# A change to a kernel

A Trainium2 kernel in Tile for eight cores. Each change is traced through the code before it is run; then its result is given, and at the end why.

## The inputs

From the reference program:

~~~python
kernel_name = 'mk_prb_d1_jaxref_r8_249ffe'
~~~

The reference program's inputs, by name, type and shape, before any split over the cores:

~~~text
L0_attn_u: bfloat16 [2, 2048, 128]
L0_attn_in_proj_w: bfloat16 [642, 128]
L0_attn_conv_w: bfloat16 [384, 1, 4]
L0_attn_conv_b: bfloat16 [384]
L0_attn_dt_bias: bfloat16 [2]
L0_attn_A_log: bfloat16 [2]
L0_attn_D_param: bfloat16 [2]
L0_attn_norm_w: bfloat16 [256]
L0_attn_out_proj_w: bfloat16 [128, 256]
L0_ffn_gate_w: bfloat16 [8, 128]
L0_ffn_w1: bfloat16 [8, 341, 128]
L0_ffn_w2: bfloat16 [8, 341, 128]
L0_ffn_w3: bfloat16 [8, 128, 341]
~~~

## The kernel

This version passes the check below.

~~~python
import contextlib
import numpy as np
import concourse.bass as bass
from concourse import mybir
BF = mybir.dt.bfloat16
F32 = mybir.dt.float32
ACT = mybir.ActivationFunctionType
ALU = mybir.AluOpType
ALL = ("core_a", "core_b", "hbm")
GROUPS = [list(range(8))]
M3 = (113, 113, 115)
CAP = 64
BUFS = {"m": 1, "h": 4, "acc0": 1, "acc1": 1, "acc2": 1}
def input_shard_spec():
    return {
        "L0_ffn_w1": (ALL, None, None),
        "L0_ffn_w2": (ALL, None, None),
        "L0_ffn_w3": (ALL, None, None),
    }
def core_table():
    t = np.zeros((8, 128, 8), np.float32)
    for r in range(8):
        j = r % 4
        t[r, :, 0] = 1.0 if j > 0 else 0.0
        t[r, :, 1] = 1.0 if j > 0 else 0.0
        t[r, :, 2] = 1.0 if j > 1 else 0.0
        t[r, :, 3] = 1.0 if j > 2 else 0.0
        t[r, :, 4] = 1.0 - t[r, :, 2]
        t[r, :, 5] = 1.0 - t[r, :, 3]
    return t
def kernel(tc, ins, outs):
    nc = tc.nc
    pe, dve, act, pool, sp = nc.tensor, nc.vector, nc.scalar, nc.gpsimd, nc.sync
    u = ins["L0_attn_u"].rearrange("b l d -> (b l) d")
    ins = {k: (v[tuple(slice(None) for _ in v.shape)]) for k, v in ins.items()}
    win = ins["L0_attn_in_proj_w"]
    pid = nc.partition_id()
    table = nc.inline_tensor(core_table(), name="core_table")
    AP = bass.AP
    with (
        tc.sbuf_pool(name="sb", bufs=1) as sb,
        tc.sbuf_pool(name="rot", bufs=3) as rot,
        tc.psum_pool(name="ps", bufs=1) as ps,
        contextlib.ExitStack() as stack,
    ):
        walls = [sb.tile([128, 8, 2 * m + 128], BF, name=f"wall{j}") for j, m in enumerate(M3)]
        sall = sb.tile([128, 8, 130], BF, name="sall")
        bigs = [sb.tile([128, 8, 256], BF, name=f"big{h}") for h in range(2)]
        cc = stack.enter_context(tc.collective(replica_groups=GROUPS, shared_outs=[t[:] for t in (*walls, sall, *bigs)], sems=6))
        ET = mybir.EngineType
        stack.enter_context(tc.manual_schedule(engines={ET.Activation, ET.Pool, ET.PE, ET.DVE, ET.SP}))
        incs = []
        def send(k, dst, src):
            incs.append(cc.remote_dma_broadcast_einops(dst[:], src, remote_sem=cc.sems[k], repeat="R p f -> S p R f"))
        def arrived(k, dst):
            cc.wait_inc(cc.sems[k], incs[k], acquire=[dst[:]])
        def bank(name, tag="m"):
            return ps.tile([128, 512], F32, name=name, tag=tag, bufs=BUFS[tag])
        def bankb(name, tag="m"):
            return ps.tile([128, 1024], BF, name=name, tag=tag, bufs=BUFS[tag])
        def bcast_row(ap1d, n):
            return ap1d.unsqueeze(0).broadcast_to([128, n])
        alog = sb.tile([128, 2], BF, name="alog")
        act.dma_start(out=alog[:], in_=bcast_row(ins["L0_attn_A_log"], 2))
        wx = sb.tile([128, 3, 128], BF, name="wx")
        act.dma_start(out=wx[:], in_=win[256:640, :].rearrange("(p j) c -> p j c", j=3))
        us = sb.tile([128, 5, 128], BF, name="us")
        pool.memset(us[:, 4, :], 0.0)
        dg = sb.tile([10, 128], BF, name="dg")
        pool.dma_start(out=dg[2:10, :], in_=ins["L0_ffn_gate_w"][:, :])
        pool.dma_start(out=dg[0:2, :], in_=win[640:642, :])
        dtb = sb.tile([128, 2], BF, name="dtb")
        act.dma_start(out=dtb[:], in_=bcast_row(ins["L0_attn_dt_bias"], 2))
        onesb = sb.tile([128, 512], BF, name="onesb")
        dve.memset(onesb[:], 1.0)
        sp.dma_start(out=us[:, 0:4, :].rearrange("p (h j) c -> p h (j c)", h=2), in_=u[bass.ds(pid * 512, 512), :].rearrange("(h p j) c -> p h (j c)", h=2, j=2))
        sp.dma_start(out=us[0:3, 4, :], in_=u[bass.ds(((pid + 7) % 8) * 512 + 509, 3), :])
        wz = sb.tile([128, 2, 128], BF, name="wz")
        w1n = sb.tile([115, 3, 128], BF, name="w1n")
        w2n = sb.tile([115, 3, 128], BF, name="w2n")
        w3n = sb.tile([128, 341], BF, name="w3n")
        for dst, src in ((w1n, ins["L0_ffn_w1"]), (w2n, ins["L0_ffn_w2"])):
            win3 = AP(tensor=src.tensor, offset=src.offset, ap=[[128, 115], [113 * 128, 3], [1, 128]])
            sp.dma_start(out=dst[:], in_=win3)
        sp.dma_start(out=w3n[:], in_=ins["L0_ffn_w3"][0, :, :])
        tab = sb.tile([128, 8], F32, name="tab")
        sp.dma_start(out=tab[:], in_=table[bass.ds(pid, 1), :, :].rearrange("o p k -> p (o k)"))
        cw = sb.tile([128, 384, 4], BF, name="cw")
        sp.dma_start(out=cw[:].rearrange("p o k -> p (o k)"), in_=ins["L0_attn_conv_w"].rearrange("o a k -> (o a k)").unsqueeze(0).broadcast_to([128, 1536]))
        nw = sb.tile([128, 2], BF, name="nw")
        sp.dma_start(out=nw[:], in_=ins["L0_attn_norm_w"].rearrange("(h p) -> p h", p=128))
        dpar = sb.tile([128, 2], BF, name="dpar")
        sp.dma_start(out=dpar[:], in_=bcast_row(ins["L0_attn_D_param"], 2))
        wo = sb.tile([128, 256], BF, name="wo")
        sp.dma_start(out=wo[:], in_=ins["L0_attn_out_proj_w"][:, :])
        cbr = sb.tile([128, 384], BF, name="cbr")
        dve.memset(cbr[:], 0.0)
        sp.dma_start(out=cbr[0:1, :], in_=ins["L0_attn_conv_b"].unsqueeze(0))
        sp.dma_start(out=wz[:], in_=win[0:256, :].rearrange("(p j) c -> p j c", j=2))
        cbc = sb.tile([128, 1], BF, name="cbc")
        for h in range(2):
            sp.dma_start(out=cbc[h * 64:(h + 1) * 64, :], in_=ins["L0_attn_conv_b"][320:384].unsqueeze(1))
        onesf = sb.tile([128, 128], F32, name="onesf")
        dve.memset(onesf[:], 1.0)
        epst = sb.tile([128, 1], F32, name="epst")
        dve.memset(epst[:], 1e-5)
        identb = sb.tile([128, 128], BF, name="identb")
        pool.affine_select(out=identb[:], in_=onesb[:, 0:128], pattern=[[1, 128]], compare_op=ALU.is_equal, fill=0.0, base=0, channel_multiplier=-1)
        identf = sb.tile([128, 128], F32, name="identf")
        pool.affine_select(out=identf[:], in_=onesf[:], pattern=[[1, 128]], compare_op=ALU.is_equal, fill=0.0, base=0, channel_multiplier=-1)
        upf = sb.tile([128, 128], F32, name="upf")
        pool.affine_select(out=upf[:], in_=onesf[:], pattern=[[1, 128]], compare_op=ALU.is_ge, fill=0.0, base=0, channel_multiplier=-1)
        wss = [sb.tile([128, 2 * m + 128], BF, name=f"ws{j}") for j, m in enumerate(M3)]
        for j, m in enumerate(M3):
            pool.memset(wss[j][96:128, 2 * m:2 * m + 128], 0.0)
        upb = sb.tile([128, 128], BF, name="upb")
        pool.affine_select(out=upb[:], in_=onesb[:, 0:128], pattern=[[1, 128]], compare_op=ALU.is_ge, fill=0.0, base=0, channel_multiplier=-1)
        iob = sb.tile([128, 128, 8], BF, name="iob")
        pool.iota(iob[:], pattern=[[1, 128], [0, 8]], base=1, channel_multiplier=0, allow_small_or_imprecise_dtypes=True)
        iota = sb.tile([128, 8], F32, name="iota")
        pool.iota(iota[:], pattern=[[1, 8]], base=0, channel_multiplier=0, allow_small_or_imprecise_dtypes=True)
        def warmup(n, tag="acc0"):
            warm = bank("warm", tag)
            for _ in range(n):
                pe.matmul(warm[:], lhsT=onesb[:, 0:128], rhs=onesb[:], start=True, stop=True)
        warmup(7)
        aneg = sb.tile([128, 2], F32, name="aneg")
        act.activation(out=aneg[:], in_=alog[:], func=ACT.Exp)
        wxT = sb.tile([128, 384], BF, name="wxT")
        wT = sb.tile([128, 4, 384], BF, name="wT")
        pwx = bankb("pwx", "h")
        ptd = bankb("ptd", "acc1")
        dgT = sb.tile([128, 10], BF, name="dgT")
        ptu = bankb("ptu")
        for i in range(4):
            pe.transpose(ptu[:, i * 128:(i + 1) * 128], us[:, i, :], identb[:])
        for j in range(3):
            pe.transpose(pwx[:, j * 128:(j + 1) * 128], wx[:, j, :], identb[:])
        uT = sb.tile([128, 512], BF, name="uT")
        unused = sb.tile([128, 1], F32, name="unused")
        act.activation(out=unused[:], in_=epst[:], func=ACT.Sqrt)
        dve.tensor_scalar(out=aneg[:], in0=aneg[:], scalar1=-1.0, scalar2=None, op0=ALU.mult)
        st6 = sb.tile([128, 5, 6], F32, name="st6")
        mv = sb.tile([128, 5, 2], F32, name="mv")
        for i in range(5):
            dve.bn_stats(st6[:, i, :], us[:, i, :])
        for i in range(5):
            dve.bn_aggr(mv[:, i, :], st6[:, i, :])
        rstd = sb.tile([128, 5], F32, name="rstd")
        pe.transpose(ptd[:, 0:10], dg[:, :], identb[0:10, 0:10])
        act.copy(uT[:], ptu[:, 0:512])
        act.copy(dgT[:], ptd[:, 0:10])
        act.activation(out=rstd[:], in_=mv[:, :, 1], func=ACT.Sqrt, bias=epst[:])
        act.activation(out=unused[:], in_=epst[:], func=ACT.Softplus)
        act.copy(wxT[:].rearrange("c (p j) -> c j p", j=3), pwx[:, 0:384].rearrange("c (j p) -> c j p", j=3))
        def expert_T(j):
            m = M3[j]
            pt = ps.tile([128, 384], BF, name=f"ptf{j}", tag=("m", "h", "acc0")[j], bufs=BUFS[("m", "h", "acc0")[j]])
            pe.transpose(pt[:, 0:m], w1n[0:m, j, :], identb[0:m, 0:m])
            pe.transpose(pt[:, 128:128 + m], w2n[0:m, j, :], identb[0:m, 0:m])
            pe.transpose(pt[0:m, 256:384], w3n[:, j * 113:j * 113 + m], identb[:])
            src = pt[:, 0:256].rearrange("p (a b) -> p a b", a=2)[:, :, 0:m]
            act.copy(wss[j][:, 0:2 * m].rearrange("p (a b) -> p a b", a=2), src)
            act.copy(wss[j][0:m, 2 * m:2 * m + 128], pt[0:m, 256:384])
        dve.reciprocal(out=rstd[:], in_=rstd[:])
        pg = bank("pg", "acc1")
        pgv = pg[:, 0:40].rearrange("p (i e) -> p i e", i=4)
        for i in range(4):
            pe.matmul(pgv[:, i, :], lhsT=uT[:, i * 128:(i + 1) * 128], rhs=dgT[:], start=True, stop=True)
        pe.matmul(pg[:, 40:50], lhsT=onesb[:, 0:128], rhs=dgT[:], start=True, stop=True)
        lg = sb.tile([128, 4, 10], F32, name="lg")
        dve.tensor_tensor(out=lg[:], in0=pg[:, 40:50].unsqueeze(1).broadcast_to([128, 4, 10]), in1=mv[:, 0:4, 0].unsqueeze(2).broadcast_to([128, 4, 10]), op=ALU.mult)
        dve.tensor_tensor(out=lg[:], in0=pgv, in1=lg[:], op=ALU.subtract)
        dve.tensor_tensor(out=lg[:], in0=lg[:], in1=rstd[:, 0:4].unsqueeze(2).broadcast_to([128, 4, 10]), op=ALU.mult)
        dtl = sb.tile([128, 2, 4], F32, name="dtl")
        dve.tensor_tensor(out=dtl[:], in0=lg[:, :, 0:2].rearrange("p i h -> p h i"), in1=dtb[:].unsqueeze(2).broadcast_to([128, 2, 4]), op=ALU.add)
        dt = sb.tile([128, 2, 4], F32, name="dt")
        act.activation(out=dt[:], in_=dtl[:], func=ACT.Softplus)
        expert_T(0)
        expert_T(1)
        expert_T(2)
        act.activation(out=unused[:], in_=epst[:], func=ACT.Exp)
        dve.tensor_tensor(out=rstd[:, 4:5], in0=rstd[:, 4:5], in1=tab[:, 0:1], op=ALU.mult)
        xn = sb.tile([128, 5, 128], BF, name="xn")
        def normed(*chunks):
            for i in chunks:
                dve.tensor_scalar(out=xn[:, i, :], in0=us[:, i, :], scalar1=mv[:, i, 0:1], scalar2=rstd[:, i:i + 1], op0=ALU.subtract, op1=ALU.mult)
        normed(4, 0, 1)
        dtA = sb.tile([128, 2, 4], F32, name="dtA")
        dve.tensor_tensor(out=dtA[:], in0=dt[:], in1=aneg[:].unsqueeze(2).broadcast_to([128, 2, 4]), op=ALU.mult)
        normed(2, 3)
        nw16 = sb.tile([128, 2], F32, name="nw16")
        pool.tensor_scalar(out=nw16[:], in0=nw[:], scalar1=16.0, scalar2=None, op0=ALU.mult)
        for k in range(4):
            pool.tensor_tensor(out=wT[:, k, :], in0=wxT[:], in1=cw[:, :, k], op=ALU.mult)
            if k:
                send(k - 1, walls[k - 1], wss[k - 1][:])
        DM = sb.tile([128, 2, 4, 128], BF, name="DM")
        for h in range(2):
            pool.tensor_tensor(out=DM[:, h], in0=upf[:].unsqueeze(1).broadcast_to([128, 4, 128]), in1=dt[:, h, :].unsqueeze(2).broadcast_to([128, 4, 128]), op=ALU.mult)
        cbf = sb.tile([128, 1], F32, name="cbf")
        pool.tensor_copy(cbf[:], cbc[:])
        c2w = sb.tile([128, 4, 2, 64], BF, name="c2w")
        for a in range(2):
            pool.tensor_copy(c2w[:, :, a, :], wT[:, :, 320:384])
        warmup(4, "acc2")
        pcum = bank("pcum", "acc1")
        pe.matmul(pcum[:, 0:8], lhsT=upf[:], rhs=dtA[:].rearrange("p h i -> p (h i)"), start=True, stop=True)
        cum = sb.tile([128, 2, 4], F32, name="cum")
        dve.tensor_copy(cum[:], pcum[:, 0:8].rearrange("p (h i) -> p h i", h=2))
        prs = [bank("pr"), bank("pr", "h")]
        def rows(h):
            for i in range(4):
                pe.matmul(prs[h][:, i * 128:(i + 1) * 128], lhsT=cum[:, h, i:i + 1].broadcast_to([128, 128]), rhs=identf[:], start=True, stop=True)
        ptx = bankb("ptx", "acc2")
        pe.transpose(ptx[:, 512:516], xn[0:4, 4, :], identb[0:4, 0:4])
        for i in range(4):
            pe.transpose(ptx[:, i * 128:(i + 1) * 128], xn[:, i, :], identb[:])
        rows(0)
        rows(1)
        xT = sb.tile([128, 516], BF, name="xT")
        act.copy(xT[:, 1:4], ptx[:, 512:515])
        for h in range(2):
            act.copy(xT[:, 4 + h * 256:260 + h * 256].rearrange("c (p j) -> c j p", j=2), ptx[:, h * 256:(h + 1) * 256].rearrange("c (j p) -> c j p", j=2))
        pxs = {}
        def conv_xb(i):
            px = pxs[i] = bank("px", "h" if i < 3 else "acc0")
            for k in range(4):
                pe.matmul(px[:, 0:320], lhsT=xT[:, i * 128 + k + 1:i * 128 + k + 129], rhs=wT[:, k, 0:320], start=(k == 0), stop=False)
            pe.matmul(px[:, 0:320], lhsT=onesb[:, 0:128], rhs=cbr[:, 0:320], start=False, stop=True)
        m8 = sb.tile([128, 4, 8], F32, name="m8")
        for i in range(4):
            dve.max(out=m8[:, i, :], in_=lg[:, i, 2:10])
        ed = sb.tile([128, 4], F32, name="ed")
        dve.tensor_tensor(out=ed[:], in0=m8[:, :, 1], in1=m8[:, :, 0], op=ALU.subtract)
        ix = sb.tile([128, 4, 8], mybir.dt.uint32, name="ix")
        for i in range(4):
            dve.max_index(out=ix[:, i, :], in_max=m8[:, i, :], in_values=lg[:, i, 2:10])
        ixf = sb.tile([128, 4, 2], F32, name="ixf")
        dve.tensor_copy(ixf[:], ix[:, :, 0:2])
        oh = sb.tile([128, 2, 4, 8], F32, name="oh")
        for k in range(2):
            dve.tensor_tensor(out=oh[:, k], in0=iota[:].unsqueeze(1).broadcast_to([128, 4, 8]), in1=ixf[:, :, k].unsqueeze(2).broadcast_to([128, 4, 8]), op=ALU.is_equal)
        mask = sb.tile([128, 32], BF, name="mask")
        dve.tensor_tensor(out=mask[:].rearrange("p (i e) -> p i e", i=4), in0=oh[:, 0], in1=oh[:, 1], op=ALU.add)
        pm = sb.tile([128, 4, 8], BF, name="pm")
        ovi = sb.tile([1, 1], mybir.dt.int32, name="ovi")
        def positions():
            pos = bank("pos", "acc1")
            pe.matmul(pos[:, 0:32], lhsT=upb[:], rhs=mask[:], start=True, stop=True)
            pe.matmul(pos[:, 32:64], lhsT=onesb[:, 0:128], rhs=mask[:], start=True, stop=True)
            dve.tensor_tensor(out=pm[:].rearrange("p i e -> p (i e)"), in0=pos[:, 0:32], in1=mask[:], op=ALU.mult)
            dve.tensor_reduce(out=ovi[:], in_=pos[0:1, 32:64], axis=mybir.AxisListType.X, op=ALU.max)
        P = [sb.tile([128, 2, CAP, 8], BF, name=f"P{h}") for h in range(2)]
        Pw = [sb.tile([128, 2, CAP, 8], BF, name=f"Pw{h}") for h in range(2)]
        PT = [sb.tile([128, 8, 128], BF, name=f"PT{h}") for h in range(2)]
        xg = [sb.tile([128, 2, 512], BF, name=f"xg{h}") for h in range(2)]
        def select(hf, base=0):
            for jj in range(2):
                dve.tensor_tensor(out=P[hf][:, jj], in0=iob[:, base:base + CAP, :], in1=pm[:, 2 * hf + jj, :].unsqueeze(1).broadcast_to([128, CAP, 8]), op=ALU.is_equal)
        def gather(hf, g, copy, tag="m"):
            px = bank("pgx", tag)
            pv = px[:].rearrange("c (e j s) -> c e j s", e=4, j=2)
            for jj in range(2):
                pe.matmul(pv[:, :, jj, :], lhsT=xn[:, 2 * hf + jj, :], rhs=P[hf][:, jj, :, 4 * g:4 * g + 4].rearrange("p s e -> p e s"), start=True, stop=True)
            copy(xg[hf][:, g, :], px[:])
        def weigh(hf, eng):
            for jj in range(2):
                eng.tensor_tensor(out=Pw[hf][:, jj], in0=P[hf][:, jj], in1=route[:, 2 * hf + jj, :].unsqueeze(1).broadcast_to([128, CAP, 8]), op=ALU.mult)
        def turn(hf, tag="h"):
            pt = bankb("ptp", tag)
            for e in range(8):
                pe.transpose(pt[:, e * 128:(e + 1) * 128], Pw[hf][:, :, :, e].rearrange("p j s -> p (j s)"), identb[:])
            act.copy(PT[hf][:].rearrange("p e t -> p (e t)"), pt[:])
        L = sb.tile([128, 2, 4, 128], BF, name="L")
        Ld = sb.tile([128, 2, 4, 128], BF, name="Ld")
        Ec = sb.tile([128, 4, 128], F32, name="Ec")
        for h in range(2):
            prv = prs[h][:].rearrange("p (i t) -> p i t", i=4)
            ag = rot.tile([128, 4, 128], F32, name="ag", tag="ag", bufs=2)
            dve.tensor_tensor(out=ag[:], in0=prv, in1=cum[:, h, :].unsqueeze(2).broadcast_to([128, 4, 128]), op=ALU.subtract)
            act.activation(out=Ec[h * 64:(h + 1) * 64], in_=prv[h * 64:(h + 1) * 64], func=ACT.Exp)
            act.activation(out=L[:, h], in_=ag[:], func=ACT.Exp)
        positions()
        ptz = bankb("ptz", "acc1")
        for h in range(2):
            pe.transpose(ptz[:, 256 + h * 128:384 + h * 128], wo[:, h * 128:(h + 1) * 128], identb[:])
        for j in range(2):
            pe.transpose(ptz[:, j * 128:(j + 1) * 128], wz[:, j, :], identb[:])
        wzT = sb.tile([128, 256], BF, name="wzT")
        woT = sb.tile([128, 2, 128], BF, name="woT")
        select(0)
        act.activation(out=ed[:], in_=ed[:], func=ACT.Exp)
        for h in range(2):
            dve.tensor_scalar(out=L[:, h], in0=L[:, h], scalar1=1.0, scalar2=None, op0=ALU.min)
        conv_xb(0)
        conv_xb(1)
        gather(0, 0, dve.tensor_copy)
        gather(0, 1, dve.tensor_copy, "h")
        tw = sb.tile([128, 2, 4], F32, name="tw")
        dve.tensor_scalar(out=tw[:, 1], in0=ed[:], scalar1=1.0, scalar2=None, op0=ALU.add)
        dve.reciprocal(out=tw[:, 0], in_=tw[:, 1])
        dve.tensor_tensor(out=tw[:, 1], in0=ed[:], in1=tw[:, 0], op=ALU.mult)
        for k in range(2):
            dve.tensor_tensor(out=oh[:, k], in0=oh[:, k], in1=tw[:, k].unsqueeze(2).broadcast_to([128, 4, 8]), op=ALU.mult)
        route = sb.tile([128, 4, 8], BF, name="route")
        dve.tensor_tensor(out=route[:], in0=oh[:, 0], in1=oh[:, 1], op=ALU.add)
        conv_xb(2)
        conv_xb(3)
        for j in range(3):
            arrived(j, walls[j])
        xB = sb.tile([128, 4, 320], BF, name="xB")
        for i in range(4):
            act.activation(out=xB[:, i, :], in_=pxs[i][:, 0:320], func=ACT.Silu)
        C2 = sb.tile([128, 512], BF, name="C2")
        def conv_c():
            pc = bank("pc", "acc2")
            for k in range(4):
                pe.matmul(pc[:], lhsT=c2w[:, k].rearrange("p a b -> p (a b)"), rhs=xT[:, k + 1:k + 513], start=(k == 0), stop=(k == 3))
            act.activation(out=C2[:], in_=pc[:], func=ACT.Silu, bias=cbf[:])
        sz = sb.tile([128, 2, 512], BF, name="sz")
        def gate_z(h, tag="m"):
            pz = bank("pz", tag)
            pe.matmul(pz[:], lhsT=wzT[:, h * 128:(h + 1) * 128], rhs=xT[:, 4:516], start=True, stop=True)
            act.activation(out=sz[:, h, :], in_=pz[:], func=ACT.Silu)
        units = [(hf, g, j) for hf in range(2) for g in range(2) for j in range(3)]
        youts = [ps.tile([128, 2, 128], F32, name=f"yout{jj}", tag=f"acc{jj + 1}", bufs=1) for jj in range(2)]
        live = {}
        ys = {}
        def first(n, tag="h"):
            hf, g, j = units[n]
            m, wv = M3[j], walls[j]
            p1 = bank("p1", tag)
            for e in range(4):
                pe.matmul(p1[0:m, e * 128:(e + 1) * 128], lhsT=wv[:, 4 * g + e, 0:m], rhs=xg[hf][:, g, e * 128:(e + 1) * 128], start=True, stop=True)
            s1 = rot.tile([128, 512], BF, name="s1", tag="s1" + tag, bufs=BUFS[tag] + 2)
            act.activation(out=s1[0:m, :], in_=p1[0:m, :], func=ACT.Silu)
            live[n] = s1
        def second(n, tag="h"):
            hf, g, j = units[n]
            m, wv = M3[j], walls[j]
            p2 = bank("p2", tag)
            for e in range(4):
                pe.matmul(p2[0:m, e * 128:(e + 1) * 128], lhsT=wv[:, 4 * g + e, m:2 * m], rhs=xg[hf][:, g, e * 128:(e + 1) * 128], start=True, stop=True)
            a = rot.tile([128, 512], BF, name="a", tag="a" + tag, bufs=BUFS[tag])
            dve.tensor_tensor(out=a[0:m, :], in0=live[n][0:m, :], in1=p2[0:m, :], op=ALU.mult)
            live[n] = a
        def third(n):
            hf, g, j = units[n]
            m, wv = M3[j], walls[j]
            if j == 0:
                ys[hf, g] = bank("y", "acc0")
            y, a = ys[hf, g], live.pop(n)
            for e in range(4):
                pe.matmul(y[:, e * 128:(e + 1) * 128], lhsT=a[0:m, e * 128:(e + 1) * 128], rhs=wv[0:m, 4 * g + e, 2 * m:2 * m + 128],
                          start=(j == 0 and e == 0), stop=(j == 2), skip_group_check=True)
        def keep(hf, g, copy, tag="ysb", bufs=4):
            ysb = rot.tile([128, 512], BF, name="ysb", tag=tag, bufs=bufs)
            copy(ysb[:], ys[hf, g][:])
            ys[hf, g] = ysb
        def add_input():
            for hf in range(2):
                for jj in range(2):
                    pe.matmul(youts[jj][:, hf, :], lhsT=identb[:], rhs=us[:, 2 * hf + jj, :], start=(hf == 0), stop=False, skip_group_check=True)
        def combine(hf, g):
            ysb = ys.pop((hf, g))
            for e in range(4):
                for jj in range(2):
                    r = slice(jj * 64, (jj + 1) * 64)
                    pe.matmul(youts[jj][:, hf, :], lhsT=PT[hf][r, 4 * g + e, :], rhs=ysb[r, e * 128:(e + 1) * 128],
                              start=False, stop=True, skip_group_check=True)
        def spill(hf):
            select(hf, CAP)
            weigh(hf, pool)
            turn(hf, "m")
            for g in range(2):
                gather(hf, g, act.copy)
                for j in range(3):
                    n = units.index((hf, g, j))
                    first(n, "m")
                    second(n, "m")
                    third(n)
                keep(hf, g, act.copy, "ysm", 1)
                combine(hf, g)
        o = outs[0].rearrange("b l d -> (b l) d").rearrange("(r h p j) c -> h p r (j c)", r=8, h=2, j=2)
        def finish_half(hf):
            res = sb.tile([128, 2, 128], BF, name=f"res{hf}")
            for jj in range(2):
                i = 2 * hf + jj
                dve.scalar_tensor_tensor(out=res[:, jj, :], in0=pms[:, i * 128:(i + 1) * 128], scalar=rr[:, i:i + 1], in1=youts[jj][:, hf, :], op0=ALU.mult, op1=ALU.add)
            send(4 + hf, bigs[hf], res[:].rearrange("p j c -> p (j c)"))
        def store_half(hf):
            arrived(4 + hf, bigs[hf])
            for q in range(2):
                sp.dma_start(out=o[hf][:, 4 * q:4 * q + 4, :], in_=bigs[hf][:, 4 * q:4 * q + 4, :])
        BT = sb.tile([64, 512], BF, name="BT")
        Bw = sb.tile([128, 4, 2, 64], BF, name="Bw")
        Mt = sb.tile([128, 2, 4, 128], BF, name="Mt")
        R = sb.tile([128, 3, 128], F32, name="R")
        pay = sb.tile([128, 130], BF, name="pay")
        pp = sb.tile([128, 4], F32, name="pp")
        S4 = sb.tile([128, 512], F32, name="S4")
        G = sb.tile([128, 4, 128], BF, name="G")
        st = sb.tile([128, 4, 128], BF, name="st")
        CE = sb.tile([128, 512], BF, name="CE")
        sel = sb.tile([128, 3, 128], BF, name="sel")
        selD = sb.tile([128, 3, 2], BF, name="selD")
        cf = sb.tile([128, 2], F32, name="cf")
        sin = sb.tile([128, 128], F32, name="sin")
        yg = sb.tile([128, 2, 512], BF, name="yg")
        sq = sb.tile([128, 2, 512], BF, name="sq")
        rr = sb.tile([128, 4], F32, name="rr")
        rsx = sb.tile([128, 4], F32, name="rsx")
        rsg = sb.tile([128, 4], mybir.dt.int32, name="rsg")
        rst = sb.tile([128, 4], F32, name="rst")
        pms = sb.tile([128, 512], F32, name="pms")
        held = {}
        def bt():
            ptb = bankb("ptb", "h")
            for i in range(4):
                pe.transpose(ptb[0:64, i * 128:(i + 1) * 128], xB[:, i, 256:320], identb[:])
            act.copy(BT[:], ptb[0:64, 0:512])
        def weighted_b():
            for h in range(2):
                dve.tensor_tensor(out=Bw[:, :, h, :], in0=xB[:, :, 256:320], in1=Ld[:, h, :, 127].unsqueeze(2).broadcast_to([128, 4, 64]), op=ALU.mult)
        def decays():
            dve.memset(pp[:, 0:1], 1.0)
            dve.tensor_copy(pp[:, 1:2], Ec[:, 0, 127:128])
            for i in range(1, 3):
                dve.tensor_tensor(out=pp[:, i + 1:i + 2], in0=pp[:, i:i + 1], in1=Ec[:, i, 127:128], op=ALU.mult)
            dve.tensor_tensor(out=pay[:, 128:130].bitcast(F32), in0=pp[:, 3:4], in1=Ec[:, 3, 127:128], op=ALU.mult)
        def state_products():
            psS = bank("psS")
            for i in range(4):
                for h in range(2):
                    pe.matmul(psS[h * 64:(h + 1) * 64, i * 128:(i + 1) * 128], lhsT=Bw[:, i, h, :], rhs=xB[:, i, h * 128:(h + 1) * 128], start=True, stop=True)
            act.copy(S4[:], psS[:])
        def states():
            for i in range(1, 4):
                dst = R[:, i, :] if i < 3 else pay[:, 0:128]
                src = R[:, i - 1, :] if i > 1 else S4[:, 0:128]
                dve.scalar_tensor_tensor(out=dst, in0=src, scalar=Ec[:, i, 127:128], in1=S4[:, i * 128:(i + 1) * 128], op0=ALU.mult, op1=ALU.add)
            send(3, sall, pay[:])
        def scaled_c():
            pool.tensor_tensor(out=CE[:], in0=C2[:], in1=Ec[:].rearrange("p i t -> p (i t)"), op=ALU.mult)
        def gram():
            pgm = bank("pgm", "h")
            for i in range(4):
                pe.matmul(pgm[:, i * 128:(i + 1) * 128], lhsT=BT[:, i * 128:(i + 1) * 128], rhs=C2[0:64, i * 128:(i + 1) * 128], start=True, stop=True)
            act.copy(G[:].rearrange("p i t -> p (i t)"), pgm[:])
        def mix(h):
            dve.tensor_tensor(out=Mt[:, h], in0=Ld[:, h], in1=G[:], op=ALU.mult)
            pool.tensor_tensor(out=Mt[:, h], in0=Mt[:, h], in1=DI[:, h, :].unsqueeze(1).broadcast_to([128, 4, 128]), op=ALU.add)
        def carry():
            mine = bass.ds((pid // 4) * 4, 3)
            dve.tensor_copy(selD[:], sall[:, mine, 128:130])
            dve.tensor_tensor(out=sel[:], in0=sall[:, mine, 0:128], in1=tab[:, 1:4].unsqueeze(2).broadcast_to([128, 3, 128]), op=ALU.mult)
            dve.tensor_tensor(out=cf[:], in0=selD[:].bitcast(F32)[:, 1:3, 0], in1=tab[:, 2:4], op=ALU.mult)
            dve.tensor_tensor(out=cf[:], in0=cf[:], in1=tab[:, 4:6], op=ALU.add)
            dve.scalar_tensor_tensor(out=sin[:], in0=sel[:, 0, :], scalar=cf[:, 0:1], in1=sel[:, 1, :], op0=ALU.mult, op1=ALU.add)
        def carry_states():
            dve.scalar_tensor_tensor(out=st[:, 0, :], in0=sin[:], scalar=cf[:, 1:2], in1=sel[:, 2, :], op0=ALU.mult, op1=ALU.add)
            for i in range(1, 4):
                dve.scalar_tensor_tensor(out=st[:, i, :], in0=st[:, 0, :], scalar=pp[:, i:i + 1], in1=(R[:, i - 1, :] if i > 1 else S4[:, 0:128]), op0=ALU.mult, op1=ALU.add)
        def local_outputs(h):
            py = held[h] = bank("py", ("m", "h")[h])
            hs = slice(h * 64, (h + 1) * 64)
            for i in range(4):
                pe.matmul(py[:, i * 128:(i + 1) * 128], lhsT=xB[:, i, h * 128:(h + 1) * 128], rhs=Mt[:, h, i, :], start=(i == 0), stop=False, skip_group_check=True)
        def carried_outputs(h):
            hs = slice(h * 64, (h + 1) * 64)
            for i in range(4):
                pe.matmul(held[h][:, i * 128:(i + 1) * 128], lhsT=st[hs, i, :], rhs=CE[hs, i * 128:(i + 1) * 128], start=False, stop=True, skip_group_check=True)
            dve.tensor_tensor(out=yg[:, h, :], in0=held[h][:], in1=sz[:, h, :], op=ALU.mult)
        def squares(h):
            act.activation(out=sq[:, h, :], in_=yg[:, h, :], func=ACT.Square)
        def square_sums():
            pss = held["pss"] = bank("pss", "h")
            sqv = sq[:].rearrange("p h (q t j) -> p h q j t", q=2, j=2)
            for i in range(4):
                for h in range(2):
                    pe.matmul(pss[:, i:i + 1], lhsT=sqv[:, h, i // 2, i % 2, :], rhs=onesb[:, 0:1], start=(h == 0), stop=(h == 1))
            dve.tensor_scalar(out=rsx[:], in0=pss[:, 0:4], scalar1=256e-5, scalar2=None, op0=ALU.add)
            dve.tensor_scalar(out=rsg[:], in0=rsx[:].bitcast(mybir.dt.int32), scalar1=1, scalar2=None, op0=ALU.logical_shift_right)
            dve.tensor_scalar(out=rr[:].bitcast(mybir.dt.int32), in0=rsg[:], scalar1=-1.0, scalar2=float(0x5F3759DF), op0=ALU.mult, op1=ALU.add)
        def newton():
            for _ in range(2):
                pool.tensor_tensor(out=rst[:], in0=rr[:], in1=rr[:], op=ALU.mult)
                pool.tensor_tensor(out=rst[:], in0=rst[:], in1=rsx[:], op=ALU.mult)
                pool.tensor_scalar(out=rst[:], in0=rst[:], scalar1=-0.5, scalar2=1.5, op0=ALU.mult, op1=ALU.add)
                pool.tensor_tensor(out=rr[:], in0=rr[:], in1=rst[:], op=ALU.mult)
        def project():
            pm = held["pm"] = bank("pm")
            ygv = yg[:].rearrange("p h (q t j) -> p h q j t", q=2, j=2)
            for i in range(4):
                for h in range(2):
                    pe.matmul(pm[:, i * 128:(i + 1) * 128], lhsT=ygv[:, h, i // 2, i % 2, :], rhs=woT[:, h, :], start=(h == 0), stop=(h == 1))
            act.copy(pms[:], pm[:])
        DI = sb.tile([128, 2, 128], BF, name="DI")
        for h in range(2):
            pool.tensor_tensor(out=DI[:, h, :], in0=identb[:], in1=dpar[:, h:h + 1].broadcast_to([128, 128]), op=ALU.mult)
        def out_weights():
            for h in range(2):
                act.activation(out=woT[:, h, :], in_=ptz[:, 256 + h * 128:384 + h * 128], func=ACT.Copy, scale=nw16[:, h:h + 1])
        weigh(0, pool)
        select(1)
        first(0)
        act.copy(wzT[:].rearrange("c (p j) -> c j p", j=2), ptz[:, 0:256].rearrange("c (j p) -> c j p", j=2))
        conv_c()
        bt()
        first(1)
        for h in range(2):
            dve.tensor_tensor(out=Ld[:, h], in0=L[:, h], in1=DM[:, h], op=ALU.mult)
        weighted_b()
        state_products()
        decays()
        scaled_c()
        second(0)
        first(2)
        gram()
        states()
        second(1)
        first(3)
        mix(0)
        arrived(3, sall)
        plan = {
            0: [lambda: mix(1), lambda: gather(1, 0, act.copy, "h"), lambda: gate_z(0)],
            1: [carry, lambda: gate_z(1, "h"), lambda: weigh(1, pool)],
            2: [carry_states, lambda: keep(0, 0, act.copy), lambda: gather(1, 1, act.copy)],
            3: [lambda: turn(0, "m"), add_input, out_weights],
            4: [lambda: local_outputs(0), lambda: carried_outputs(0), lambda: local_outputs(1), lambda: carried_outputs(1)],
            5: [lambda: squares(0), lambda: combine(0, 0), lambda: keep(0, 1, act.copy), lambda: squares(1)],
            6: [project, newton],
            7: [lambda: combine(0, 1)],
            8: [lambda: keep(1, 0, act.copy)],
            9: [lambda: combine(1, 0)],
            11: [lambda: keep(1, 1, act.copy), lambda: combine(1, 1)],
        }
        before = {6: [lambda: turn(1), square_sums]}
        for n in range(12):
            if n + 4 < 12:
                first(n + 4)
            if n + 2 < 12:
                second(n + 2)
            for f in before.get(n, ()):
                f()
            third(n)
            for f in plan.get(n, ()):
                f()
            if n == 5:
                over = nc.values_load(ovi[0:1, 0:1], engines=(ET.Activation, ET.Pool, ET.PE, ET.DVE), min_val=0, max_val=128)
            if n == 8:
                with tc.If(over > CAP, preferred_fallthrough_block=False):
                    spill(0)
            if n == 9:
                finish_half(0)
        with tc.If(over > CAP, preferred_fallthrough_block=False):
            spill(1)
        finish_half(1)
        for hf in range(2):
            store_half(hf)
~~~

## The check

Each version is built for the chip and then run in the instruction-level simulator with its race detector on. The run must end, and the outputs must be finite and agree with the reference within bounds. A version can fail by a data race, a semaphore race, a deadlock, NaN or inf, wrong values, a read of memory that it has not written, or a refusal by the build. The simulator fills memory that was never written with NaN and refuses most reads of bytes that still belong to an earlier tile. Tile gives a tile its slot at its first write; tiles of one tag take their slots in the order in which the code first writes them, while other ready work may be reordered; a deadlock over slots is found when the kernel is built. The race detector takes semaphore waits and drains, with what follows from them, as order. Queue order serves between TensorE's matmuls and transposes, except in the row-tile case below; on another engine it does not order a compute instruction's write after an earlier compute instruction's read, whatever the distance. It also counts as data races, when nothing orders them, two engines on one PSUM bank and 32-partition quadrant, reads included; two matmuls from different row tiles of one tiling mode into one bank and quadrant; and two Pool instructions in which different Q7 cores both read or both write the same 16 partitions, the cores being counted from each operand's start partition. A wait on an engine's compute instruction covers its earlier compute instructions. Most reads of SBUF or PSUM bytes last written under another tensor's name are refused, padding included.

## Change 1, to the kernel above

~~~diff
--- before.py
+++ after.py
@@ -106,8 +106,6 @@
         dve.memset(epst[:], 1e-5)
         identb = sb.tile([128, 128], BF, name="identb")
         pool.affine_select(out=identb[:], in_=onesb[:, 0:128], pattern=[[1, 128]], compare_op=ALU.is_equal, fill=0.0, base=0, channel_multiplier=-1)
-        identf = sb.tile([128, 128], F32, name="identf")
-        pool.affine_select(out=identf[:], in_=onesf[:], pattern=[[1, 128]], compare_op=ALU.is_equal, fill=0.0, base=0, channel_multiplier=-1)
         upf = sb.tile([128, 128], F32, name="upf")
         pool.affine_select(out=upf[:], in_=onesf[:], pattern=[[1, 128]], compare_op=ALU.is_ge, fill=0.0, base=0, channel_multiplier=-1)
         wss = [sb.tile([128, 2 * m + 128], BF, name=f"ws{j}") for j, m in enumerate(M3)]
@@ -153,15 +151,19 @@
         act.activation(out=rstd[:], in_=mv[:, :, 1], func=ACT.Sqrt, bias=epst[:])
         act.activation(out=unused[:], in_=epst[:], func=ACT.Softplus)
         act.copy(wxT[:].rearrange("c (p j) -> c j p", j=3), pwx[:, 0:384].rearrange("c (j p) -> c j p", j=3))
+        ptf = {}
         def expert_T(j):
             m = M3[j]
-            pt = ps.tile([128, 384], BF, name=f"ptf{j}", tag=("m", "h", "acc0")[j], bufs=BUFS[("m", "h", "acc0")[j]])
+            pt = ptf[j] = ps.tile([128, 384], BF, name=f"ptf{j}", tag=("m", "h", "acc0")[j], bufs=BUFS[("m", "h", "acc0")[j]])
             pe.transpose(pt[:, 0:m], w1n[0:m, j, :], identb[0:m, 0:m])
             pe.transpose(pt[:, 128:128 + m], w2n[0:m, j, :], identb[0:m, 0:m])
             pe.transpose(pt[0:m, 256:384], w3n[:, j * 113:j * 113 + m], identb[:])
+        def expert_copy(j):
+            m, pt = M3[j], ptf[j]
             src = pt[:, 0:256].rearrange("p (a b) -> p a b", a=2)[:, :, 0:m]
-            act.copy(wss[j][:, 0:2 * m].rearrange("p (a b) -> p a b", a=2), src)
-            act.copy(wss[j][0:m, 2 * m:2 * m + 128], pt[0:m, 256:384])
+            copy = (act.copy, act.copy, dve.tensor_copy)[j]
+            copy(wss[j][:, 0:2 * m].rearrange("p (a b) -> p a b", a=2), src)
+            copy(wss[j][0:m, 2 * m:2 * m + 128], pt[0:m, 256:384])
         dve.reciprocal(out=rstd[:], in_=rstd[:])
         pg = bank("pg", "acc1")
         pgv = pg[:, 0:40].rearrange("p (i e) -> p i e", i=4)
@@ -179,6 +181,8 @@
         expert_T(0)
         expert_T(1)
         expert_T(2)
+        expert_copy(0)
+        expert_copy(1)
         act.activation(out=unused[:], in_=epst[:], func=ACT.Exp)
         dve.tensor_tensor(out=rstd[:, 4:5], in0=rstd[:, 4:5], in1=tab[:, 0:1], op=ALU.mult)
         xn = sb.tile([128, 5, 128], BF, name="xn")
@@ -188,46 +192,55 @@
         normed(4, 0, 1)
         dtA = sb.tile([128, 2, 4], F32, name="dtA")
         dve.tensor_tensor(out=dtA[:], in0=dt[:], in1=aneg[:].unsqueeze(2).broadcast_to([128, 2, 4]), op=ALU.mult)
+        dA = sb.tile([128, 2, 2, 4], BF, name="dA")
+        dve.tensor_copy(dA[:, 0], dtA[:])
+        dve.tensor_tensor(out=dA[:, 1], in0=dtA[:], in1=dA[:, 0], op=ALU.subtract)
         normed(2, 3)
+        warmup(4, "acc2")
+        pcum = bank("pcum", "acc1")
+        for k in range(2):
+            pe.matmul(pcum[:, 0:8], lhsT=upb[:], rhs=dA[:, k].rearrange("p h i -> p (h i)"), start=(k == 0), stop=(k == 1))
+        cum = sb.tile([128, 2, 4], F32, name="cum")
+        dve.tensor_copy(cum[:], pcum[:, 0:8].rearrange("p (h i) -> p h i", h=2))
+        expert_copy(2)
         nw16 = sb.tile([128, 2], F32, name="nw16")
         pool.tensor_scalar(out=nw16[:], in0=nw[:], scalar1=16.0, scalar2=None, op0=ALU.mult)
         for k in range(4):
             pool.tensor_tensor(out=wT[:, k, :], in0=wxT[:], in1=cw[:, :, k], op=ALU.mult)
             if k:
                 send(k - 1, walls[k - 1], wss[k - 1][:])
-        DM = sb.tile([128, 2, 4, 128], BF, name="DM")
-        for h in range(2):
-            pool.tensor_tensor(out=DM[:, h], in0=upf[:].unsqueeze(1).broadcast_to([128, 4, 128]), in1=dt[:, h, :].unsqueeze(2).broadcast_to([128, 4, 128]), op=ALU.mult)
         cbf = sb.tile([128, 1], F32, name="cbf")
         pool.tensor_copy(cbf[:], cbc[:])
         c2w = sb.tile([128, 4, 2, 64], BF, name="c2w")
         for a in range(2):
             pool.tensor_copy(c2w[:, :, a, :], wT[:, :, 320:384])
-        warmup(4, "acc2")
-        pcum = bank("pcum", "acc1")
-        pe.matmul(pcum[:, 0:8], lhsT=upf[:], rhs=dtA[:].rearrange("p h i -> p (h i)"), start=True, stop=True)
-        cum = sb.tile([128, 2, 4], F32, name="cum")
-        dve.tensor_copy(cum[:], pcum[:, 0:8].rearrange("p (h i) -> p h i", h=2))
+        DM = sb.tile([128, 2, 4, 128], BF, name="DM")
+        for h in range(2):
+            pool.tensor_tensor(out=DM[:, h], in0=upf[:].unsqueeze(1).broadcast_to([128, 4, 128]), in1=dt[:, h, :].unsqueeze(2).broadcast_to([128, 4, 128]), op=ALU.mult)
         prs = [bank("pr"), bank("pr", "h")]
         def rows(h):
             for i in range(4):
-                pe.matmul(prs[h][:, i * 128:(i + 1) * 128], lhsT=cum[:, h, i:i + 1].broadcast_to([128, 128]), rhs=identf[:], start=True, stop=True)
+                for k in range(2):
+                    pe.matmul(prs[h][:, i * 128:(i + 1) * 128], lhsT=dA[:, k, h, i:i + 1].broadcast_to([128, 128]), rhs=upb[:], start=(k == 0), stop=(k == 1))
+        rows(0)
         ptx = bankb("ptx", "acc2")
         pe.transpose(ptx[:, 512:516], xn[0:4, 4, :], identb[0:4, 0:4])
         for i in range(4):
             pe.transpose(ptx[:, i * 128:(i + 1) * 128], xn[:, i, :], identb[:])
-        rows(0)
         rows(1)
         xT = sb.tile([128, 516], BF, name="xT")
-        act.copy(xT[:, 1:4], ptx[:, 512:515])
-        for h in range(2):
-            act.copy(xT[:, 4 + h * 256:260 + h * 256].rearrange("c (p j) -> c j p", j=2), ptx[:, h * 256:(h + 1) * 256].rearrange("c (j p) -> c j p", j=2))
+        wzT = sb.tile([128, 256], BF, name="wzT")
+        woT = sb.tile([128, 2, 128], BF, name="woT")
         pxs = {}
-        def conv_xb(i):
-            px = pxs[i] = bank("px", "h" if i < 3 else "acc0")
-            for k in range(4):
-                pe.matmul(px[:, 0:320], lhsT=xT[:, i * 128 + k + 1:i * 128 + k + 129], rhs=wT[:, k, 0:320], start=(k == 0), stop=False)
-            pe.matmul(px[:, 0:320], lhsT=onesb[:, 0:128], rhs=cbr[:, 0:320], start=False, stop=True)
+        def taps(*ks):
+            for k in ks:
+                for i in range(4):
+                    if i not in pxs:
+                        pxs[i] = bank("px", "h" if i < 3 else "acc0")
+                    if k < 0:
+                        pe.matmul(pxs[i][:, 0:320], lhsT=onesb[:, 0:128], rhs=cbr[:, 0:320], start=True, stop=False)
+                    else:
+                        pe.matmul(pxs[i][:, 0:320], lhsT=xT[:, i * 128 + k + 1:i * 128 + k + 129], rhs=wT[:, k, 0:320], start=False, stop=(k == 3))
         m8 = sb.tile([128, 4, 8], F32, name="m8")
         for i in range(4):
             dve.max(out=m8[:, i, :], in_=lg[:, i, 2:10])
@@ -239,10 +252,7 @@
         ixf = sb.tile([128, 4, 2], F32, name="ixf")
         dve.tensor_copy(ixf[:], ix[:, :, 0:2])
         oh = sb.tile([128, 2, 4, 8], F32, name="oh")
-        for k in range(2):
-            dve.tensor_tensor(out=oh[:, k], in0=iota[:].unsqueeze(1).broadcast_to([128, 4, 8]), in1=ixf[:, :, k].unsqueeze(2).broadcast_to([128, 4, 8]), op=ALU.is_equal)
         mask = sb.tile([128, 32], BF, name="mask")
-        dve.tensor_tensor(out=mask[:].rearrange("p (i e) -> p i e", i=4), in0=oh[:, 0], in1=oh[:, 1], op=ALU.add)
         pm = sb.tile([128, 4, 8], BF, name="pm")
         ovi = sb.tile([1, 1], mybir.dt.int32, name="ovi")
         def positions():
@@ -275,26 +285,32 @@
         L = sb.tile([128, 2, 4, 128], BF, name="L")
         Ld = sb.tile([128, 2, 4, 128], BF, name="Ld")
         Ec = sb.tile([128, 4, 128], F32, name="Ec")
-        for h in range(2):
+        def decay(h):
             prv = prs[h][:].rearrange("p (i t) -> p i t", i=4)
             ag = rot.tile([128, 4, 128], F32, name="ag", tag="ag", bufs=2)
-            dve.tensor_tensor(out=ag[:], in0=prv, in1=cum[:, h, :].unsqueeze(2).broadcast_to([128, 4, 128]), op=ALU.subtract)
+            for i in range(4):
+                dve.tensor_scalar(out=ag[:, i, :], in0=prv[:, i, :], scalar1=cum[:, h, i:i + 1], scalar2=0.0, op0=ALU.subtract, op1=ALU.min)
             act.activation(out=Ec[h * 64:(h + 1) * 64], in_=prv[h * 64:(h + 1) * 64], func=ACT.Exp)
+            if h == 0:
+                move_x()
             act.activation(out=L[:, h], in_=ag[:], func=ACT.Exp)
+        def move_x():
+            act.copy(xT[:, 1:4], ptx[:, 512:515])
+            for h in range(2):
+                act.copy(xT[:, 4 + h * 256:260 + h * 256].rearrange("c (p j) -> c j p", j=2), ptx[:, h * 256:(h + 1) * 256].rearrange("c (j p) -> c j p", j=2))
+        decay(0)
+        taps(-1, 0)
+        for k in range(2):
+            dve.tensor_tensor(out=oh[:, k], in0=iota[:].unsqueeze(1).broadcast_to([128, 4, 8]), in1=ixf[:, :, k].unsqueeze(2).broadcast_to([128, 4, 8]), op=ALU.is_equal)
+        dve.tensor_tensor(out=mask[:].rearrange("p (i e) -> p i e", i=4), in0=oh[:, 0], in1=oh[:, 1], op=ALU.add)
         positions()
-        ptz = bankb("ptz", "acc1")
-        for h in range(2):
-            pe.transpose(ptz[:, 256 + h * 128:384 + h * 128], wo[:, h * 128:(h + 1) * 128], identb[:])
-        for j in range(2):
-            pe.transpose(ptz[:, j * 128:(j + 1) * 128], wz[:, j, :], identb[:])
-        wzT = sb.tile([128, 256], BF, name="wzT")
-        woT = sb.tile([128, 2, 128], BF, name="woT")
+        decay(1)
         select(0)
         act.activation(out=ed[:], in_=ed[:], func=ACT.Exp)
+        act.activation(out=unused[:], in_=epst[:], func=ACT.Silu)
         for h in range(2):
-            dve.tensor_scalar(out=L[:, h], in0=L[:, h], scalar1=1.0, scalar2=None, op0=ALU.min)
-        conv_xb(0)
-        conv_xb(1)
+            pool.tensor_tensor(out=Ld[:, h], in0=L[:, h], in1=DM[:, h], op=ALU.mult)
+        taps(1, 2, 3)
         gather(0, 0, dve.tensor_copy)
         gather(0, 1, dve.tensor_copy, "h")
         tw = sb.tile([128, 2, 4], F32, name="tw")
@@ -305,13 +321,15 @@
             dve.tensor_tensor(out=oh[:, k], in0=oh[:, k], in1=tw[:, k].unsqueeze(2).broadcast_to([128, 4, 8]), op=ALU.mult)
         route = sb.tile([128, 4, 8], BF, name="route")
         dve.tensor_tensor(out=route[:], in0=oh[:, 0], in1=oh[:, 1], op=ALU.add)
-        conv_xb(2)
-        conv_xb(3)
+        ptz = bankb("ptz", "acc2")
+        for j in range(2):
+            pe.transpose(ptz[:, j * 128:(j + 1) * 128], wz[:, j, :], identb[:])
         for j in range(3):
             arrived(j, walls[j])
         xB = sb.tile([128, 4, 320], BF, name="xB")
         for i in range(4):
             act.activation(out=xB[:, i, :], in_=pxs[i][:, 0:320], func=ACT.Silu)
+        act.copy(wzT[:].rearrange("c (p j) -> c j p", j=2), ptz[:, 0:256].rearrange("c (j p) -> c j p", j=2))
         C2 = sb.tile([128, 512], BF, name="C2")
         def conv_c():
             pc = bank("pc", "acc2")
@@ -421,8 +439,10 @@
                 pe.transpose(ptb[0:64, i * 128:(i + 1) * 128], xB[:, i, 256:320], identb[:])
             act.copy(BT[:], ptb[0:64, 0:512])
         def weighted_b():
+            w127 = sb.tile([128, 2, 4], BF, name="w127")
+            dve.tensor_tensor(out=w127[:], in0=L[:, :, :, 127], in1=dt[:], op=ALU.mult)
             for h in range(2):
-                dve.tensor_tensor(out=Bw[:, :, h, :], in0=xB[:, :, 256:320], in1=Ld[:, h, :, 127].unsqueeze(2).broadcast_to([128, 4, 64]), op=ALU.mult)
+                dve.tensor_tensor(out=Bw[:, :, h, :], in0=xB[:, :, 256:320], in1=w127[:, h, :].unsqueeze(2).broadcast_to([128, 4, 64]), op=ALU.mult)
         def decays():
             dve.memset(pp[:, 0:1], 1.0)
             dve.tensor_copy(pp[:, 1:2], Ec[:, 0, 127:128])
@@ -500,17 +520,16 @@
         for h in range(2):
             pool.tensor_tensor(out=DI[:, h, :], in0=identb[:], in1=dpar[:, h:h + 1].broadcast_to([128, 128]), op=ALU.mult)
         def out_weights():
+            pto = bankb("pto", "h")
             for h in range(2):
-                act.activation(out=woT[:, h, :], in_=ptz[:, 256 + h * 128:384 + h * 128], func=ACT.Copy, scale=nw16[:, h:h + 1])
+                pe.transpose(pto[:, h * 128:(h + 1) * 128], wo[:, h * 128:(h + 1) * 128], identb[:])
+                act.activation(out=woT[:, h, :], in_=pto[:, h * 128:(h + 1) * 128], func=ACT.Copy, scale=nw16[:, h:h + 1])
         weigh(0, pool)
         select(1)
         first(0)
-        act.copy(wzT[:].rearrange("c (p j) -> c j p", j=2), ptz[:, 0:256].rearrange("c (j p) -> c j p", j=2))
         conv_c()
         bt()
         first(1)
-        for h in range(2):
-            dve.tensor_tensor(out=Ld[:, h], in0=L[:, h], in1=DM[:, h], op=ALU.mult)
         weighted_b()
         state_products()
         decays()
~~~

### Trace

1. The hunks, in order.
 - a) `identf` is removed (SBUF, 512 bytes per partition).
 - b) `expert_T` is split. Transposes stay, and `expert_copy(j)` reads `ptf[j]` (tags m, h, acc0). Copy 2 moves to VectorE.
 - c) `expert_copy(0)` and `(1)` follow the transposes.
 - d) New `dA` [128,2,2,4] bf16. `pcum` (acc1) is two bf16 matmuls with `upb`, moved ahead of the sends. `expert_copy(2)` follows `cum`, and `DM` moves later. `rows` accumulates two matmuls per block. `rows(0)` precedes `ptx`. `conv_xb` becomes `taps`.
 - e) `oh` and `mask` move later.
 - f) `decay(h)` clamps before Exp, and `move_x` sits inside `decay(0)`. `ptz` leaves acc1. A Silu table warm-up is added. `Ld` moves to Pool.
 - g) `ptz` (acc2) holds wz only, and its copy moves up.
 - h) `w127` replaces the `Ld` column.
 - i) `out_weights` transposes `wo` into `pto` (tag h).
 - j) The old copy and the `Ld` loop are removed.

2. Names. Is `identf` or `conv_xb` still used? `identf` was read only by `rows`, which now reads `upb[:]`. All four `conv_xb` calls are gone. `onesf` and `upf` are still defined and used. `move_x` is defined after `decay` but before `decay(0)` is called. SBUF shrinks.

3. `expert_copy(2)`. For j=2, m=115: `src` is [128,2,115] from columns 0:115 and 128:243, both written by transposes, and the destination is columns 0:230. The second copy moves `pt[0:115, 256:384]` into 230:358. An odd bf16 transpose count also zeroes one half-word, column 115 or 243, which is never read. The Pool memset of rows 96:128 overlaps rows 96:115. It precedes the copy in the code and Tile orders the pair across engines. `send(2, ...)` on Pool reads `wss[2]` after both writers. Only VectorE reads this bank.

4. Can that move deadlock? VectorE reaches the copy after `cum`, which needs `pcum`, which needs `dA` from earlier on VectorE. PE has only `warmup(4, "acc2")` between. Pool's `wT` products and sends feed none of these. `pcum` takes acc1 after `pg`, whose readers are the early `lg` operations. No cycle.

5. Arithmetic of `dA`. `dA[:,0]` is bf16(dtA) and `dA[:,1]` the bf16 residue, so about 16 bits survive. `upb[p,t]` is 1 where t-p >= 0.
 - `pcum[m, hi] = sum_p upb[p,m]*dA[p,hi]`, the prefix sum.
 - `rows`: the weight is `dA[:,k,h,i:i+1]` broadcast to 128 columns and the moving operand is `upb`, giving prefix sum t on every partition. This is what transposing `cum` gave before.
 - Shapes are [128,128] by [128,128], both bf16, into fp32 PSUM.

6. Flags in `rows`: does the second block's `start` spoil the first? For i=0: k=0 starts, k=1 adds. For i=1, start clears the whole bank's bits but not its data, as the Trainium skill's PSUM page says. Block 0 is already complete, so it keeps its sum. i=3 is the same. `pcum` has one group.

7. `taps(-1, 0)`. At k=-1 each of the four tiles gets start=True with `cbr`. k=0,1,2 add, and k=3 stops. The groups are open together, but in different banks: px0..px2 are three h slots and px3 is acc0. So no start clears another's bits. Every tap reads `xT` from column 1 up to column 515 (i=3, k=3: 388:516), and `move_x` writes 1:516.

8. Tag h by hand, four slots: pwx, ptf1, pr1, px0, then px1 and px2 on the slots of pwx and ptf1. Those are freed by ScalarE copies issued before `decay`. Live: pr1, px0, px1, px2, which is exactly four. The next is `pgx` of `gather(0, 1, ...,"h")`, which needs pr1 freed by `decay(1)`. VectorE runs `ag(1)` after `pm` and `ovi`, which need `positions()`. PE issues that before `taps(1, 2, 3)`. `decay(1)` therefore completes without the gather. `first(0)` then needs a slot, such as a px freed by the xB Silu, which precedes its own Silu on ScalarE.

9. The other tags.
 - m: ptu, ptf0, pr0, pgx, then the later tiles. pr0 is freed by `decay(0)`.
 - acc0: warm, ptf2, px3, y. px3's first write waits for `expert_copy(2)`, earlier on VectorE than `decay(0)`.
 - acc1: ptd, pg, pcum, pos, youts[0]. pos is freed by `pm` and `ovi`.
 - acc2: warm, ptx, ptz, pc, youts[1]. ptz waits for `move_x`; pc waits for the wzT copy, queued on ScalarE after the xB Silus and before C2.
 No tile waits for a reader that sits behind it.

10. ScalarE in `decay(0)`: Ec, `move_x`, L. `move_x` needs `ptx`, which PE writes after `rows(0)`. The first tap needing xT comes after `rows(1)`. Does PE block while `ptx` is outstanding? No, it is issued before them.

11. PSUM collisions in `decay`: four VectorE reads and one ScalarE read share the bank. Is read against read ordered? Tile serializes any same-bank pair of two engines within a tensor, so Ec follows the fourth `ag`. `pto` interleaves a transpose, a ScalarE read, a transpose and a read in one bank. The same ordering holds, and the first read needs only the first transpose.

12. `decay` operands: `scalar1=cum[:, h, i:i+1]` is an fp32 [128,1] pointer and 0.0 an immediate. There is one PSUM tensor input. exp(min(x,0)) equals min(exp(x),1), so dropping the later clamp leaves the value. Masking still comes from `DM`, whose `upf` factor zeroes the rest.

13. `Ld` on Pool: L and DM are SBUF operands starting at partition 0, as is the output, so each core keeps its own partitions. It waits for `L(1)` from ScalarE, and no work ahead of that needs later Pool instructions. `weigh(0, pool)` comes after. `mix` reads Ld on VectorE through a Tile dependency. No PSUM operand.

14. `w127`: `L[:, :, :, 127]` and `dt` are both [128,2,4] with h then i. The old value was L times DM at t=127, where `upf[p,127]` is 1 for all p, so it equals L*dt. Per h, `w127[:, h, :]` broadcasts to [128,4,64].

15. `pto` at n=3: ahead of it on h are p1 of unit 7 and p2 of unit 5. Their readers precede it on ScalarE and VectorE. The `a` slot for unit 5 (four buffers) needs `third(1)`, issued long before. `woT` is complete before `project` at n=6, and `nw16` was written early on Pool. youts[1] no longer competes with `ptz`.

16. Order of the `mask` chain: `ixf`, `oh`, `mask`, then `positions`. `oh` is written before the later weighting, so nothing reads it early. The sends keep their semaphores, `cc.sems[0..2]`, and their order. The placement of the waits inside `wait_inc` is not printed, but the diff moves nothing behind them that the sends they count need.

17. Weighing. The riskiest accesses are the four simultaneous px tiles beside pr1 in tag h, and `pto` read between two transposes. The first closes because pr1 is released by `decay(1)` with no need of the gather. The second closes because Tile orders same-bank pairs. The hi/lo split keeps enough precision for the decays. No fault was found; a pass is forecast.

Verdict before the run: it passes the check (chance of passing: 92 in 100).

### Result

The version passed the check.

## Why change 1 passed

A near version deadlocked:

~~~text
concourse.bass_interp.DeadlockException: Deadlock detected!
Tile px_369 (needed by I-370, InstMatmult from kernel.py::240) is waiting for a slot of tag 'acc0' of pool 'ps' (bufs=1); all of that tag's slots are held by ptf2_249.
If the tiles on a line above must be live at the same time, raise bufs= for their tag or give some of them another tag.
Core 0, ins I-371, InstMatmult from kernel.py::242 deadlocked waiting for instruction I-370, InstMatmult from kernel.py::240 to start in instruction I-371
Core 0, ins I-372, InstMatmult from kernel.py::242 deadlocked waiting for instruction I-371, InstMatmult from kernel.py::242 to start in instruction I-372
[cut]
~~~

From that version to this one:

~~~diff
--- before.py
+++ after.py
@@ -197,4 +197,11 @@
         dve.tensor_tensor(out=dA[:, 1], in0=dtA[:], in1=dA[:, 0], op=ALU.subtract)
         normed(2, 3)
+        warmup(4, "acc2")
+        pcum = bank("pcum", "acc1")
+        for k in range(2):
+            pe.matmul(pcum[:, 0:8], lhsT=upb[:], rhs=dA[:, k].rearrange("p h i -> p (h i)"), start=(k == 0), stop=(k == 1))
+        cum = sb.tile([128, 2, 4], F32, name="cum")
+        dve.tensor_copy(cum[:], pcum[:, 0:8].rearrange("p (h i) -> p h i", h=2))
+        expert_copy(2)
         nw16 = sb.tile([128, 2], F32, name="nw16")
         pool.tensor_scalar(out=nw16[:], in0=nw[:], scalar1=16.0, scalar2=None, op0=ALU.mult)
@@ -211,10 +218,4 @@
         for h in range(2):
             pool.tensor_tensor(out=DM[:, h], in0=upf[:].unsqueeze(1).broadcast_to([128, 4, 128]), in1=dt[:, h, :].unsqueeze(2).broadcast_to([128, 4, 128]), op=ALU.mult)
-        warmup(4, "acc2")
-        pcum = bank("pcum", "acc1")
-        for k in range(2):
-            pe.matmul(pcum[:, 0:8], lhsT=upb[:], rhs=dA[:, k].rearrange("p h i -> p (h i)"), start=(k == 0), stop=(k == 1))
-        cum = sb.tile([128, 2, 4], F32, name="cum")
-        dve.tensor_copy(cum[:], pcum[:, 0:8].rearrange("p (h i) -> p h i", h=2))
         prs = [bank("pr"), bank("pr", "h")]
         def rows(h):
@@ -311,5 +312,4 @@
             pool.tensor_tensor(out=Ld[:, h], in0=L[:, h], in1=DM[:, h], op=ALU.mult)
         taps(1, 2, 3)
-        expert_copy(2)
         gather(0, 0, dve.tensor_copy)
         gather(0, 1, dve.tensor_copy, "h")
~~~

The fragile place is tag `acc0`, with one buffer (`"acc0": 1`). `ptf2` takes it in `expert_T(2)`; the next tile is `px` for i=3, first written in `taps(-1, 0)`. It gets the slot once `expert_copy(2)` has read `ptf2`.

Here `expert_copy(2)` follows the copy into `cum`, ahead of `decay(0)`. It and the VectorE work ahead of it wait only for work issued earlier, so the slot is free in time.

The near version put it after `taps(1, 2, 3)`. The message says `px_369`, needed by I-370, waits while `ptf2_249` holds `acc0`; I-371 and I-372 queue behind it. Only the i=3 `px` has tag `acc0`, so I-370 is its `cbr` matmul, with the k=0 taps next. The rest of the cycle was cut from the message but follows from the code: VectorE reaches `pm` in `positions()` before the copy, `pm` needs the `pos` matmuls, and PE issues those after I-370.

The rule comes from the check's text and the message: tiles of a tag are first written in code order, and a full tag waits for a release. The build found the cycle, so the near version was never run.

The near version's `send(2, ...)` also stood before any copy into `wss[2]`, likely sending unwritten bytes (not run). The passing order cures that too.

On a chip. No chip run of this version is shown, and a pass in the simulator leaves that open.

The trace in hindsight. Step 9 decided it: "px3's first write waits for `expert_copy(2)`, earlier on VectorE than `decay(0)`" is the protecting order.

Step 17 is false in "four simultaneous px tiles beside pr1 in tag h": three are in h, the fourth is in `acc0`. It therefore put the main risk in h, while the near version broke in `acc0`.

Step 15 is false in "youts[1] no longer competes with `ptz`": `ptz` moved from acc1 to acc2, so it now shares with youts[1] and has stopped sharing with youts[0]. Step 9 lists this correctly.

Step 16 left `wait_inc` open as unprinted; by default the call itself holds no engine. The pass bears out the precision claim of step 17 for the tested inputs.

To carry over. When a PSUM evacuation moves later or to another engine, find the next tile of its single-buffered tag, and check that the evacuation does not sit on its engine behind work needing TensorE instructions issued after that tile's first write.
